# Category-conditioned layer followed by a mixture of experts

A Trainium2 kernel in raw Bass, and a series of changes to it. Each change is traced through the code, then its result is given.

The kernel multiplies each chunk of tokens by a weight matrix chosen by its category, adds a bias, stores the rows in `h_rows`, routes tokens to experts, and then runs each expert's two matrix products, adds the scaled results to gathered rows of `x` and writes them to `out`. Most fp32 operands are split into a HI part, copied mainly by the scalar engine, and a LO part, subtracted by the vector engine, and the tensor engine sums the HI and LO products in PSUM. The first product of each expert is a seven-product block scheme over `w1s` and `xes`; the quarter of step 0 is a plain block product in `first_quarter`. The sync and gpsimd engines load weights into `stage`, gather rows and store results. Semaphore counts alone order the engines, and several SBUF tensors share bytes with tensors from an earlier phase, such as `early_rows` with `w2s`.

## The inputs

The reference program's inputs, by name, type and shape:

~~~text
x: float32 [4, 1024, 512]
itok_B_0_63: int32 [4]
L0_cond_W: float32 [64, 512, 512]
L0_cond_b: float32 [64, 512]
L0_ffn_Wr: float32 [512, 8]
L0_ffn_W1: float32 [8, 512, 2048]
L0_ffn_W2: float32 [8, 2048, 512]
~~~

## The kernel

This version passes the check below. Parts that the changes do not touch are left out, as marked.

~~~python
import concourse.bass as bass
from concourse import mybir
from contextlib import ExitStack
def moe_kernel(nc, x, x_t, cat, cond_w, cond_wt, cond_b, cond_br, w_r, w_1, w_2, out, h_rows):
    f32, f32r = mybir.dt.float32, mybir.dt.float32r
    bf16, f16, u32 = mybir.dt.bfloat16, mybir.dt.float16, mybir.dt.uint32
    ALU = mybir.AluOpType
    ACTF = mybir.ActivationFunctionType
    AX = mybir.AxisListType
    P = 128
    TOKENS, D = x.shape
    E = w_r.shape[1]
    F = w_1.shape[2]
    CATS = cond_w.shape[0]
    BATCH = cat.shape[1]
    CAP = TOKENS // E
    DK = D // P
    CH = 512
    TPC = CH // P
    NCH = TOKENS // CH
    NT = TOKENS // P
    CPB = NCH // BATCH
    SB = CAP // P
    FT = F // P
    QF = CH // P
    QN = F // CH
    HB = 2 * QF
    HI, LO = 0, 1
    TPB = TPC * CPB
    G = 32
    M_TURN = [4, 8, 13, 18]
    M_SUM = [5, 10, 13, 18]
    ROUTE = [6, 11, 15, 20]
    CHOOSE = [8, 13, 18, 23]
    PLACE = [10, 15, 20, 25]
    FILL = [13, 18, 23, 27]
    SPLIT_X = [None, None, (3, 4), (6, 7), (12, 14), (16, 17), (21, 22), (22, 24)]
    SPLIT_W = [None, (4, 4, 5, 5), (11, 11, 12, 13), (16, 17, 18, 19)]
    KEEP_FIRST = 12
    LATE = 4
    EARLY = TOKENS - LATE * P
    BY_TILE = NT - 2 * TPC
    SPLIT_W1 = {NT - 9: 0, NT - 8: 3}
    FIRST_ORDER = (0, 3)
    NEXT_ORDER = (1, 0, 2, 3)
    TW = CH // 2
# ... lines 47 to 49 left out
    GROUPS = (2, 2, 2, 1)
    P1, P2, P3, P4 = (A11, B11), (A12, B21), (S4, B22), (A22, T4)
    P5, P6, P7 = (S1, T1), (S2, T2), (S3, T3)
    EVENTS = 10
    P5A, P5B, P6A, P2B, P7A, P3A, P7B, P3B, P4A, P4B = range(1, EVENTS + 1)
    FIRST_EVENTS = HB // 2
    Q = 4
    SKIP = 2 * TOKENS
    HALF = TOKENS // 2
    LOWER = 8192.0
    G = 32
    NG = CAP // G
    NQ = P // G
    ctx = ExitStack()
    with ctx:
        def sb(name, shape, dt):
            return ctx.enter_context(nc.sbuf_tensor(name, shape, dt))
        def sem(name):
            return ctx.enter_context(nc.semaphore(name))
        stage = sb("stage", [P, 4, DK, CH], f32)
        with nc.sbuf_tensor("x_more", [P, 2, DK, CH], f32) as x_more:
# ... lines 71 to 74 left out
        with nc.sbuf_tensor("early_rows", [P, SB, D], f32) as early_rows, \
                nc.sbuf_tensor("late_rest", [P, LATE, D], f32) as late_rest:
            pass
        w2s = sb("w2_split", [P, 2, 2, DK, CH], f32r)
        with nc.sbuf_tensor("xt_first", [P, 2, DK, CH], f32), \
                nc.sbuf_tensor("late_parts", [P, 3, LATE, D], bf16) as late_parts:
            pass
        with nc.sbuf_tensor("w1_sums", [P, 4, 2, TW], f32) as w1_sums, \
                nc.sbuf_tensor("x_split0", [P, 2, GROUPS[0], 2, TW], f32r) as x_split0, \
                nc.sbuf_tensor("x_split1", [P, 2, GROUPS[1], 2, TW], f32r) as x_split1, \
                nc.sbuf_tensor("x_split2", [P, 2, GROUPS[2], 2, TW], f32r) as x_split2, \
                nc.sbuf_tensor("h_first", [P, QF, 2, CH], f32), \
                nc.sbuf_tensor("first_x_sums", [P, 4, 2, TW], f32) as first_x_sums, \
                nc.sbuf_tensor("first_b12", [P, 2, 2, TW], f32r) as first_b12:
# ... lines 89 to 95 left out
        with nc.sbuf_tensor("turned", [P, DK, CH], f32) as turned:
# ... lines 97 to 147 left out
        y_ps = ctx.enter_context(nc.psum_tensor("y_ps", [P, SB, D], f32))
        acc_ps = ctx.enter_context(nc.psum_tensor("acc_ps", [P, 2, CH], f32))
        tp_ps = ctx.enter_context(nc.psum_tensor("tp_ps", [P, 2, CH], f32))
        bank_pairs = [[acc_ps[:, 0, :], acc_ps[:, 1, :]], [tp_ps[:, 1, :], tp_ps[:, 0, :]]]
        def upper(u):
            return bank_pairs[u % 2]
        def lower(u):
            return bank_pairs[1 - u % 2]
        LEFT, RIGHT = slice(0, TW), slice(TW, CH)
        cond_ps = [acc_ps[:, 0, :], acc_ps[:, 1, :], tp_ps[:, 1, :]]
        def cond_bank(n):
            return y_ps[:, 3, :] if n == TPC - 1 else cond_ps[n if n < TPC else (n - TPC) % 3]
# ... lines 160 to 242 left out
        A_LOADS = [BATCH, BATCH - 1, 1, 2]
# ... lines 244 to 249 left out
        def w1_sum(n):
            return w1_sums[:, n, :, :]
        def w1_raw(fh, kh, slot):
            return stage[:, slot, 2 * kh:2 * kh + 2, fh * TW:(fh + 1) * TW]
        def w1_group(grp, slot):
            if grp == 0:
                return stage[:, slot, :, 0:TW]
            if grp == 3:
                return w1_raw(1, 1, slot)
            return w1_sums[:, 2 * (grp - 1):2 * grp, :, :].rearrange("p b k n -> p (b k) n")
        def x_raw(kh, th):
            return turned[:, 2 * kh:2 * kh + 2, th * TW:(th + 1) * TW]
        def x_group(grp):
            if grp == 0:
                return turned[:, :, 0:TW]
            if grp == 3:
                return x_raw(1, 1)
            return x_sums[:, 2 * (grp - 1):2 * grp, :, :].rearrange("p b k n -> p (b k) n")
        def split_part(tiles, grp, part):
            return tiles[grp][:, part, :, :, :].rearrange("p b k n -> p (b k) n")
        def first_a21(part):
            return w1s[A21[0]][:, part, A21[1], :, :]
        def first_x(block, part):
            return first_b12[:, part, :, :] if block == B12 else xes[block[0]][:, part, block[1], :, :]
        def steps(i, u, per):
            return i * (QN * per) + u * per
        def since(i, u, per):
            return steps(i, u - 1, per)
        def event(i, u, n):
            return steps(i, u, EVENTS) + (FIRST_EVENTS - EVENTS) + n
        x_v = x.rearrange("(e t p) d -> p e t d", p=P, t=BATCH)
        h_v = h_rows.rearrange("(c t p) d -> p c t d", p=P, t=TPC)
        block = ctx.enter_context(nc.Block(no_gpsimd_drain=True))
        @block.sync
        def _(sp):
            def load_w1(e, q, slot):
                sp.dma_start(stage[:, slot, :, :],
                             w1_v[:, bass.ds(e, 1), :, q * CH:(q + 1) * CH].rearrange("p o k f -> p (o k) f")
                             ).then_inc(s_stage[slot], 16)
            def load_w2(n, slot):
                sp.dma_start(stage[:, 2 + slot, :, :],
                             w2_v[:, bass.ds(n, 1), :, :].rearrange("p o k d -> p (o k) d")
                             ).then_inc(s_stage[2 + slot], 16)
            sp.dma_start(cat_sb[0:1, :], cat).then_inc(s_cat, 16)
            sp.wait_ge(s_cat, 16)
            def load_cat(b):
                return sp.value_load(cat_sb[0:1, b:b + 1])
            cats = [load_cat(0)]
            def cond_view(b):
                return cond_w[bass.ds(cats[b], 1), :, :].rearrange("o (k p) h -> p (o k) h", p=P)
            for k in range(DK):
                if k >= 1:
                    sp.dma_start(stage[:, 2, k, :], xt_v[:, k, 0:CH]).then_inc(s_x0[k], 16)
                sp.dma_start(stage[:, 1, k, :], cond_view(0)[:, k, :]).then_inc(s_w0[k], 16)
            def load_cond_wt(b):
                sp.dma_start(stage[:, 0, :, :], cond_wt[bass.ds(cats[b], 1), :, :].rearrange(
                    "o (p k) d -> p (o k) d", p=P)).then_inc(s_stage[0], 16)
            def load_xt(c):
                sp.dma_start(x_in[c % 4], xt_v[:, :, c * CH:(c + 1) * CH]).then_inc(s_xin[c % 4], 16)
            def load_bias_rows(b):
                sp.dma_start(b_rows[:, b, :], cond_br[bass.ds(cats[b], 1), :].to_broadcast([P, D])
                             ).then_inc(s_brow[b], 16)
            load_xt(1)
            load_bias_rows(0)
            load_cond_wt(0)
            cats += [load_cat(b) for b in range(1, BATCH)]
            sp.wait_ge(s_wr0, 1)
            sp.dma_start(wr32[:, :, 0:E], w_r.rearrange("(p k) e -> p k e", p=P)).then_inc(s_const, 16)
# ... lines 318 to 320 left out
            def load_next_xt(c):
                sp.wait_ge(s_xlo, DK + 2 * (c - 4))
                sp.wait_ge(s_lt, c - 3)
                load_xt(c)
            load_xt(2)
            sp.wait_ge(s_wlo, DK)
            sp.dma_start(stage[:, 1, :, :], cond_view(1)).then_inc(s_stage[1], 16)
            load_xt(3)
            sp.wait_ge(s_turn, 1)
            load_cond_wt(1)
            load_bias_rows(1)
            def load_cond(b):
                sp.wait_ge(s_wlo, DK * b)
                sp.dma_start(stage[:, 1, :, :], cond_view(b)).then_inc(s_stage[1], 16)
                load_bias_rows(b)
            load_next_xt(4)
# ... lines 337 to 347 left out
            load_w2(0, 0)
            sp.wait_ge(s_turn, BATCH)
            load_w1(0, 0, 0)
            sp.wait_ge(s_wlo, DK * BATCH)
            load_w1(0, 1, 1)
            sp.wait_ge(s_xlo, DK + 2 * (NCH - 3))
            sp.wait_ge(s_lt, NCH - 2)
            load_w2(1, 1)
            for n in range(BY_TILE, NT):
                c, t = n // TPC, n % TPC
                sp.wait_ge(s_accf, n + 1)
                sp.dma_start(h_v[:, c, t, :], rows[:, c % 2, t, :]).then_inc(s_hmid if n < NT - LATE else s_hlast, 16)
            def load_x_rows(e):
                sp.dma_start(b_rows[:, :, :], x_v[:, bass.ds(e, 1), :, :].rearrange("p o t d -> p (o t) d")
                             ).then_inc(s_xrow, 16)
            def next_w1(i, u):
                sp.wait_ge(s_w1lo, steps(i, u + 2, len(GROUPS)))
                load_w1(i + (u + 3) // QN, (u + 3) % QN, (u + 3) % 2)
            def next_w2(i, u):
                sp.wait_ge(s_w2lo, steps(i, u + 1, 2))
                load_w2(i * QN + u + 2, u % 2)
            for s in range(SB):
                sp.wait_ge(s_hg[s], 16)
            sp.wait_ge(s_w1lo, len(GROUPS))
            load_w1(0, 2, 0)
            sp.wait_ge(s_accf, NT)
            load_x_rows(0)
            with sp.Fori(0, E - 1) as i:
                for u in range(QN):
                    next_w1(i, u)
                    next_w2(i, u)
                sp.wait_ge(s_drop, i * (16 * BATCH) + 16 * BATCH)
                load_x_rows(i + 1)
            next_w1(E - 1, 0)
# ... lines 382 to 412 left out
            def store_chunk(c):
                pool.wait_ge(s_accf, TPC * (c + 1))
                pool.dma_start(h_v[:, c, :, :], rows[:, c % 2, :, :]).then_inc(s_hst[c % 2], 16)
# ... lines 416 to 443 left out
            def gather_early():
                for s in range(SB):
                    pool.indirect_dma_start(
                        out=early_rows[:, s, :], out_offset=None, in_=h_rows[0:EARLY, :],
                        in_offset=bass.IndirectOffsetOnAxis(ap=tok_all[:, 0, s:s + 1], axis=0),
                        bounds_check=EARLY - 1, oob_is_err=False).then_inc(s_hg[s], 16)
            def gather_x(e):
                for s in range(SB):
                    pool.indirect_dma_start(
                        out=rows[:, 1, s, :], out_offset=None, in_=x,
                        in_offset=bass.IndirectOffsetOnAxis(ap=tok_all[:, e, s:s + 1], axis=0),
                        bounds_check=TOKENS - 1, oob_is_err=False).then_inc(s_xg, 16)
            def gather_quarters(e, part):
                for t in range(part * NG // 2, (part + 1) * NG // 2):
                    pool.indirect_dma_start(
                        out=h_quart[:, t * P:(t + 1) * P], out_offset=None, in_=h_parts,
                        in_offset=bass.IndirectOffsetOnAxis(ap=idx_all[:, e, t:t + 1], axis=0),
                        bounds_check=NQ * TOKENS - 1, oob_is_err=False).then_inc(s_hq, 16)
# ... lines 462 to 469 left out
            def put_rows(e, s):
                pool.wait_ge(s_y, SB * (e + 1) + s + 1)
                pool.indirect_dma_start(
                    out=out, out_offset=bass.IndirectOffsetOnAxis(ap=put_all[:, e, s:s + 1], axis=0),
                    in_=rows[:, 1, s, :], in_offset=None,
                    bounds_check=TOKENS - 1, oob_is_err=False).then_inc(s_put, 16)
# ... lines 476 to 519 left out
        def _(act):
            def split_xt(c, h):
                act.wait_ge(s_xin[c % 4], 16 * (c // 4 + (c % 4 > 0)))
                if c >= 4:
                    act.wait_ge(s_acc, TPC * (c - 3))
                ks = slice(2 * h, 2 * h + 2)
                nc.scalar.activation(xts[:, c % 4, HI, ks, :], x_in[c % 4][:, ks, :], ACTF.Copy
                                     ).then_inc(s_xhi, 1)
            def split_first(k):
                act.wait_ge(s_x0[k], 16)
                nc.scalar.activation(xts[:, 0, HI, k, :], stage[:, 2, k, :], ACTF.Copy).then_inc(s_xhi, 1)
            def split_cond(b, k):
                if b == 0:
# ... lines 533 to 535 left out
                if b >= 2:
                    act.wait_ge(s_acc, TPC * CPB * (b - 1))
                cols = slice(0, CH // 2 if (b, k) == (0, 0) else CH)
                nc.scalar.activation(w2s[:, b % 2, HI, k, cols], stage[:, 1, k, cols], ACTF.Copy
                                     ).then_inc(s_whi, 1)
            def copy_turned(b):
                act.wait_ge(s_turn, b + 1)
                if b >= 1:
                    act.wait_ge(s_m, b)
                nc.scalar.activation(m_rows[:, :], turn_ps, ACTF.Copy).then_inc(s_turnc, 1)
            def copy_logits(b):
                act.wait_ge(s_mcopy, b + 1)
                act.wait_ge(s_lt, CPB * (b + 1))
                nc.scalar.activation(logits_t[:, :, :].rearrange("p c n -> p (c n)"), logits_ps, ACTF.Identity,
                                     bias=bias_g[:, b:b + 1]).then_inc(s_ltc, 1)
            def copy_slots():
                act.wait_ge(s_tab, BATCH)
                nc.scalar.activation(slots[:, :], slots_ps, ACTF.Copy).then_inc(s_slots, 1)
            def exps(b):
                act.wait_ge(s_diff, b + 1)
                nc.scalar.activation(expo[:, :, :], diff[:, :, :], ACTF.Exp).then_inc(s_exp, 1)
            def split_w1(i, u, grp):
                slot = (u + 1) % 2
                act.wait_ge(s_stage[slot], steps(i, 0, 8) + 16 * (A_LOADS[slot] + (u + 1) // 2 + 1))
                if grp in (1, 2):
                    act.wait_ge(s_comb, since(i, u + 1, 4) + 2 * grp)
                nc.scalar.activation(split_part(w1s, grp, HI), w1_group(grp, slot), ACTF.Copy
                                     ).then_inc(s_w1hi, 1)
            def split_w2(i, u, half):
                slot = u % 2
                act.wait_ge(s_stage[2 + slot], steps(i, 0, 8) + 16 * (A_LOADS[2 + slot] + u // 2 + 1))
                ks = slice(2 * half, 2 * half + 2)
                nc.scalar.activation(w2s[:, slot, HI, ks, :], stage[:, 2 + slot, ks, :], ACTF.Copy
                                     ).then_inc(s_w2hi, 1)
            act.dma_start(stage[:, 2, 0, :], xt_v[:, 0, 0:CH]).then_inc(s_x0[0], 16)
            for k in range(DK):
                split_first(k)
# ... lines 573 to 582 left out
                for c in range(2, NCH):
                    for h in range(2):
                        if SPLIT_X[c][h] == n:
                            split_xt(c, h)
                for b in range(1, BATCH):
                    for k in range(DK):
                        if SPLIT_W[b][k] == n:
                            split_cond(b, k)
                if n == FILL[-1]:
                    copy_slots()
                if n in SPLIT_W1:
                    if SPLIT_W1[n] == 3:
                        act.wait_ge(s_lt, NCH)
                        act.wait_ge(s_xlo, DK + 2 * (NCH - 1))
                    split_w1(0, -1, SPLIT_W1[n])
            nc.scalar.activation(first_a21(HI), w1_raw(1, 0, 0), ACTF.Copy).then_inc(s_w1hi, 2)
            def late_first(i):
                act.wait_ge(s_accf, NT - LATE + i + 1)
                nc.scalar.activation(late_parts[:, 0, i, :], rows[:, 1, TPC - LATE + i, :], ACTF.Copy
                                     ).then_inc(s_part[0], 1)
            def late_second(i):
                act.wait_ge(s_rest, i + 1)
                nc.scalar.activation(late_parts[:, 1, i, :], late_rest[:, i, :], ACTF.Copy
                                     ).then_inc(s_part[1], 1)
            for i in range(LATE):
                late_first(i)
                late_second(i)
            def first_hi(block, source):
                nc.scalar.activation(first_x(block, HI), source, ACTF.Copy).then_inc(s_x0hi, 1)
            def copy_first(i, u, pair):
                act.wait_ge(s_accf, steps(i, u, QF) + NT - 1 + pair)
                nc.scalar.activation(upper(u)[pair][:, LEFT], lower(u)[pair][:, LEFT], ACTF.Copy).then_inc(s_copied, 1)
            def hold_fifth(i, u, pair):
                if u > 1:
                    act.wait_ge(s_add, since(i, u, 4) - 1 + pair)
                nc.scalar.activation(held[pair], lower(u)[pair][:, RIGHT], ACTF.Copy).then_inc(s_copied, 1)
            def relu(i, u, tile):
                nc.scalar.activation(hts[:, (u % 2) * QF + tile, HI, :], (upper(u) + lower(u))[tile], ACTF.Relu).then_inc(s_hhi, 1)
            def split_x(i, grp):
                act.wait_ge(s_tp, steps(i, 0, 1) + 2 * DK)
                if grp in (1, 2):
                    act.wait_ge(s_tcomb, steps(i, 0, 1) + 2 * grp)
                act.wait_ge(s_prod, event(i, QN - 1, (P2B, P2B, P4B, P3B)[grp]))
                nc.scalar.activation(split_part(xes, grp, HI), x_group(grp), ACTF.Copy).then_inc(s_xehi, 1)
            def relus_and_w1(i, u, more):
                new = more and u == QN - 1
                if more:
                    act.wait_ge(s_prod, event(i, u, P2B))
                    split_w1(i, u, 0)
                    split_w1(i, u, 1)
                act.wait_ge(s_prod, event(i, u, P3A))
                relu(i, u, 0)
                act.wait_ge(s_prod, event(i, u, P3B))
                relu(i, u, 1)
                if new:
                    split_x(i, 0)
                    split_x(i, 1)
                elif more and u > 1:
                    split_w1(i, u, 2)
                act.wait_ge(s_prod, event(i, u, P4A))
                relu(i, u, 2)
                act.wait_ge(s_prod, event(i, u, P4B))
                relu(i, u, 3)
                if new or u == 1:
                    split_w1(i, u, 2)
                if more:
                    split_w1(i, u, 3)
                if new:
                    split_x(i, 2)
                    split_x(i, 3)
            act.wait_ge(s_tp, 2)
            first_hi(B11, y_ps[:, 0:2, LEFT])
            nc.scalar.activation(x_raw(0, 1), y_ps[:, 0:2, RIGHT], ACTF.Copy).then_inc(s_x0c, 1)
            act.wait_ge(s_tp, DK)
            first_hi(B21, y_ps[:, 2:4, LEFT])
            nc.scalar.activation(x_raw(1, 1), y_ps[:, 2:4, RIGHT], ACTF.Copy).then_inc(s_x0r, 1)
            act.wait_ge(s_x0c, 1)
            first_hi(B12, x_raw(0, 1))
            act.wait_ge(s_x0r, 1)
            first_hi(B22, x_raw(1, 1))
            for n, (block, sums) in enumerate(((T1, 1), (T2, 3), (T3, 3), (T4, 4))):
                act.wait_ge(s_x0t, sums)
                first_hi(block, first_x_sums[:, n, :, :])
            split_w1(0, 0, 1)
            act.wait_ge(s_prod, 1)
            relu(0, 0, 0)
            act.wait_ge(s_prod, 2)
            split_w1(0, 0, 0)
            for tile in range(1, QF):
                act.wait_ge(s_prod, tile + 1)
                relu(0, 0, tile)
            split_w1(0, 0, 2)
            split_w1(0, 0, 3)
            def copies(i, u):
                act.wait_ge(s_prod, event(i, u, P5A))
                copy_first(i, u, 0)
                hold_fifth(i, u, 0)
                act.wait_ge(s_prod, event(i, u, P5B))
                copy_first(i, u, 1)
                hold_fifth(i, u, 1)
            def step(i, u, last=False):
                copies(i, u)
                for half in range(2):
                    split_w2(i, u, half)
                relus_and_w1(i, u, not last)
            copies(0, 1)
            for half in range(2):
                split_w2(0, 0, half)
            act.wait_ge(s_x0lo, 8)
            relus_and_w1(0, 1, True)
            for half in range(2):
                split_w2(0, 1, half)
            with act.Fori(0, E - 1) as i:
                for u in range(2, QN + 2):
                    step(i, u)
            for u in range(2, QN):
                step(E - 1, u, u == QN - 1)
        @block.vector
        def _(dve):
            chained = [0]
            def then(ins):
                chained[0] += 1
                ins.then_inc(s_dve, 1)
                dve.wait_ge(s_dve, chained[0])
            def split_xt(c, h):
                dve.wait_ge(s_xhi, DK + 2 * (c - 1) + h + 1)
                ks = slice(2 * h, 2 * h + 2)
                nc.vector.tensor_tensor(xts[:, c % 4, LO, ks, :], x_in[c % 4][:, ks, :],
                                        xts[:, c % 4, HI, ks, :].bitcast(f32), ALU.subtract).then_inc(s_xlo, 1)
            def split_first(k):
                dve.wait_ge(s_xhi, k + 1)
                nc.vector.tensor_tensor(xts[:, 0, LO, k, :], stage[:, 2, k, :],
                                        xts[:, 0, HI, k, :].bitcast(f32), ALU.subtract).then_inc(s_xlo, 1)
            def split_cond(b, k):
                dve.wait_ge(s_whi, DK * b + k + 1)
                nc.vector.tensor_tensor(w2s[:, b % 2, LO, k, :], stage[:, 1, k, :],
                                        w2s[:, b % 2, HI, k, :].bitcast(f32), ALU.subtract).then_inc(s_wlo, 1)
# ... lines 720 to 726 left out
            def store_h(c, t):
                n = TPC * c + t
                if t == 0 and c >= 2:
                    dve.wait_ge(s_hst[c % 2], 16 * (c // 2))
                dve.wait_ge(s_acc, n + 1)
                if n % (TPC * CPB) == 0:
                    dve.wait_ge(s_brow[c // CPB], 16)
                nc.vector.tensor_tensor(rows[:, c % 2, t, :], cond_bank(n), b_rows[:, c // CPB, :],
                                        ALU.add).then_inc(s_accf, 1)
            def wide(v):
                return v.unsqueeze(2).to_broadcast([P, TPB, E])
# ... lines 738 to 795 left out
            def late_remainder(i):
                dve.wait_ge(s_part[0], i + 1)
                nc.vector.tensor_tensor(late_rest[:, i, :], rows[:, 1, TPC - LATE + i, :], late_parts[:, 0, i, :],
                                        ALU.subtract).then_inc(s_rest, 1)
            def late_third(i):
                dve.wait_ge(s_part[1], i + 1)
                dve.wait_ge(s_rest, i + 1)
                nc.vector.tensor_tensor(late_parts[:, 2, i, :], late_rest[:, i, :], late_parts[:, 1, i, :],
                                        ALU.subtract).then_inc(s_part[2], 1)
            def split_w1(i, u, grp):
                nth = FIRST_ORDER.index(grp) if u < 0 else NEXT_ORDER.index(grp) if u == 0 else grp
                dve.wait_ge(s_w1hi, steps(i, u + 1, len(GROUPS)) + nth + 1)
                nc.vector.tensor_tensor(split_part(w1s, grp, LO), w1_group(grp, (u + 1) % 2),
                                        split_part(w1s, grp, HI).bitcast(f32), ALU.subtract).then_inc(s_w1lo, 1)
            def split_a21():
                dve.wait_ge(s_w1hi, len(GROUPS))
                nc.vector.tensor_tensor(first_a21(LO), w1_raw(1, 0, 0), first_a21(HI).bitcast(f32), ALU.subtract
                                        ).then_inc(s_w1lo, 2)
            def split_w2(i, u, half):
                dve.wait_ge(s_w2hi, steps(i, u, 2) + half + 1)
                slot, ks = u % 2, slice(2 * half, 2 * half + 2)
                nc.vector.tensor_tensor(w2s[:, slot, LO, ks, :], stage[:, 2 + slot, ks, :],
                                        w2s[:, slot, HI, ks, :].bitcast(f32), ALU.subtract).then_inc(s_w2lo, 1)
# ... lines 819 to 840 left out
            def spread_quarters():
                dve.wait_ge(s_spread, 1)
                nc.vector.tensor_scalar(idx_all[:, :, :].rearrange("p e (s q) -> p q e s", q=NQ), idx_ps, -float(NQ),
                                        part[:, 0:1], ALU.mult, ALU.add).then_inc(s_quart, 1)
# ... lines 845 to 849 left out
            def first_half():
                dve.wait_ge(s_w0[0], 16)
                nc.vector.tensor_copy(w2s[:, 0, HI, 0, CH // 2:], stage[:, 1, 0, CH // 2:]).then_inc(s_whalf, 1)
                dve.wait_ge(s_whalf, 1)
            for k in range(DK):
# ... lines 855 to 889 left out
            split_a21()
            def first_lo(block, source, count):
                dve.wait_ge(s_x0hi, count)
                nc.vector.tensor_tensor(first_x(block, LO), source, first_x(block, HI).bitcast(f32), ALU.subtract
                                        ).then_inc(s_x0lo, 1)
            def first_sum(n, left, right):
                nc.vector.tensor_tensor(first_x_sums[:, n, :, :], left, right, ALU.subtract).then_inc(s_x0t, 1)
            def add_fifth(u, pair):
                nc.vector.tensor_tensor(upper(u)[pair][:, RIGHT], lower(u)[pair][:, LEFT], held[pair], ALU.add
                                        ).then_inc(s_add, 1)
            def end_fourth(u, pair):
                nc.vector.tensor_tensor(lower(u)[pair][:, RIGHT], lower(u)[pair][:, LEFT], held[pair], ALU.add
                                        ).then_inc(s_add, 1)
            def hidden_lo(i, u, tile):
                dve.wait_ge(s_hhi, steps(i, u, QF) + tile + 1)
                at = (u % 2) * QF + tile
                nc.vector.scalar_tensor_tensor(hts[:, at, LO, :], (upper(u) + lower(u))[tile], 0.0, hts[:, at, HI, :].bitcast(f32),
                                               ALU.max, ALU.subtract).then_inc(s_accf, 1)
            h_blocks = h_quart.rearrange("p (t j b) -> p b t j", b=DK, j=G)
            def transpose_chunk(k):
                nc.vector.transpose(turned[:, k, :].rearrange("p (t j) -> p t j", j=G), h_blocks[:, k, :, :]
                                    ).then_inc(s_tp, 1)
            def split_x(i, grp):
                dve.wait_ge(s_xehi, steps(i, 0, 1) + grp + 1)
                nc.vector.tensor_tensor(split_part(xes, grp, LO), x_group(grp), split_part(xes, grp, HI).bitcast(f32),
                                        ALU.subtract).then_inc(s_xelo, 1)
            def take_scale(i):
                dve.wait_ge(s_y, steps(i, 0, 1) + SB)
                nc.vector.tensor_copy(p_cur[:, :], p_all[:, bass.ds(i, 1), :].rearrange("p o s -> p (o s)")
                                      ).then_inc(s_pcur, 1)
                dve.wait_ge(s_pcur, i + 1)
                dve.wait_ge(s_xg, i * 64 + 64)
            def finish(i, s):
                dve.wait_ge(s_f2, steps(i, 0, 1) + s + 1)
                nc.vector.scalar_tensor_tensor(rows[:, 1, s, :], y_ps[:, s, :], p_cur[:, s:s + 1],
                                               rows[:, 1, s, :], ALU.mult, ALU.add).then_inc(s_y, 1)
            def add_fifths(i, u):
                dve.wait_ge(s_copied, since(i, u, 4) + 2)
                dve.wait_ge(s_prod, event(i, u, P6A))
                add_fifth(u, 0)
                dve.wait_ge(s_copied, since(i, u, 4) + 4)
                dve.wait_ge(s_prod, event(i, u, P2B))
                add_fifth(u, 1)
            def second_step():
                add_fifths(0, 1)
                dve.wait_ge(s_prod, event(0, 1, P7A))
                end_fourth(1, 0)
                split_w2(0, 0, 0)
                dve.wait_ge(s_prod, event(0, 1, P7B))
                end_fourth(1, 1)
                split_w2(0, 0, 1)
                split_w1(0, 1, 0)
                for tile in range(QF):
                    hidden_lo(0, 1, tile)
                for grp in range(1, len(GROUPS)):
                    split_w1(0, 1, grp)
                for half in range(2):
                    split_w2(0, 1, half)
            def step(i, u, last=False):
                new, done = u == QN - 1 and not last, u == QN
                for half in range(2):
                    split_w2(i, u, half)
                add_fifths(i, u)
                if done:
                    take_scale(i)
                    finish(i, 0)
                if not last:
                    split_w1(i, u, 0)
                    split_w1(i, u, 1)
                dve.wait_ge(s_prod, event(i, u, P7A))
                end_fourth(u, 0)
                hidden_lo(i, u, 0)
                dve.wait_ge(s_prod, event(i, u, P7B))
                end_fourth(u, 1)
                if done:
                    finish(i, 1)
                hidden_lo(i, u, 1)
                if new:
                    split_x(i, 0)
                    split_x(i, 1)
                elif not last:
                    split_w1(i, u, 2)
                if done:
                    finish(i, 2)
                hidden_lo(i, u, 2)
                hidden_lo(i, u, 3)
                if new:
                    split_w1(i, u, 2)
                if not last:
                    split_w1(i, u, 3)
                if new:
                    split_x(i, 2)
                    split_x(i, 3)
                if done:
                    finish(i, 3)
            dve.wait_ge(s_x0c, 1)
            first_lo(B11, y_ps[:, 0:2, LEFT], 1)
            dve.wait_ge(s_x0r, 1)
            first_lo(B21, y_ps[:, 2:4, LEFT], 2)
            first_lo(B12, x_raw(0, 1), 3)
            first_lo(B22, x_raw(1, 1), 4)
            first_sum(0, x_raw(0, 1), y_ps[:, 0:2, LEFT])
            first_sum(2, y_ps[:, 2:4, RIGHT], x_raw(0, 1))
            dve.wait_ge(s_x0t, 1)
            first_sum(1, x_raw(1, 1), first_x_sums[:, 0, :, :])
            first_lo(T1, first_x_sums[:, 0, :, :], 5)
            dve.wait_ge(s_x0t, 3)
            first_sum(3, y_ps[:, 2:4, LEFT], first_x_sums[:, 1, :, :])
            for n, block in enumerate((T2, T3, T4)):
                first_lo(block, first_x_sums[:, n + 1, :, :], 6 + n)
            hidden_lo(0, 0, 0)
            split_w1(0, 0, 1)
            split_w1(0, 0, 0)
            for tile in range(1, QF):
                hidden_lo(0, 0, tile)
            for grp in range(2, len(GROUPS)):
                split_w1(0, 0, grp)
            dve.wait_ge(s_x0lo, 8)
            dve.wait_ge(s_x0t, 4)
            dve.sem_inc(s_y, SB)
            dve.sem_inc(s_xelo, 1)
            second_step()
            make_tables()
            dve.wait_ge(s_idx, 1)
            with dve.Fori(0, E - 1) as i:
                for u in range(2, QN + 2):
                    if u == QN - 1:
                        for k in (2, 3):
                            transpose_chunk(k)
                    step(i, u)
                    if u == QN - 2:
                        dve.wait_ge(s_hq, i * (16 * NG) + 16 * NG)
# ... lines 1022 to 1030 left out
        def _(pe):
            PARTS = ((HI, HI), (HI, LO), (LO, HI))
            def m_turn(b):
                pe.wait_ge(s_stage[0], 16 * (b + 1))
                if b == 0:
                    pe.wait_ge(s_const, 16 * (BATCH + 1))
                    pe.wait_ge(s_wr0, 2)
                    pe.wait_ge(s_accf, TPC)
                else:
                    pe.wait_ge(s_mcopy, b)
# ... lines 1041 to 1050 left out
            def m_sum(b):
                pe.wait_ge(s_turnc, b + 1)
                nc.tensor.transpose(m_ps, m_rows[:, :], ident[:, :]).then_inc(s_m, 1)
# ... lines 1054 to 1093 left out
            def open_table():
                nc.tensor.matmul(slots_ps, ones[:, :], zeros[:, 0:P], start=True, stop=False)
            def turn_table():
                pe.wait_ge(s_slots, 1)
                nc.tensor.transpose(table_ps.rearrange("p s e q -> p (s e q)"), slots[:, :], ident[:, :]
                                    ).then_inc(s_tab, 1)
# ... lines 1100 to 1134 left out
            def spread_all():
                for q in range(NQ):
                    last = nc.tensor.matmul(idx_ps[:, q, :, :].rearrange("p e s -> p (e s)"),
                                            spread_w[:, q, :, :].rearrange("p a g -> p (a g)"),
                                            tok_n[:, :, :].rearrange("p e s -> p (e s)"), start=True, stop=True)
                last.then_inc(s_spread, 1)
            def keep_warm(times):
                for _ in range(times):
                    nc.tensor.matmul(acc_ps[:, 1, :], ones[:, :], zeros[:, :], start=True, stop=True)
# ... lines 1144 to 1167 left out
            def by_block(rows_of_tile, k):
                return rows_of_tile.rearrange("p (r b) -> p b r", b=DK)[:, k, :]
# ... lines 1170 to 1185 left out
            def add_early(s):
                pe.wait_ge(s_hg[s], 16)
                for k in range(DK):
                    nc.tensor.matmul(y_ps[:, k, s * P:(s + 1) * P], by_block(early_rows[:, s, :], k), ident[:, :],
                                     start=(s == 0), stop=False, is_transpose=True, skip_group_check=True)
# ... lines 1191 to 1199 left out
            WITH_HIGH = ((HI, HI), (LO, HI))
            WITH_LOW = ((HI, LO),)
            def multiply(operands, out, pair, passes=WITH_HIGH + WITH_LOW, start=False):
                (wg, wb), (xg, xb) = operands
                f = slice(pair * P, (pair + 1) * P)
# ... lines 1205 to 1209 left out
                return last
            def times_block(tile, kh, th, passes):
                fh, pair = tile // 2, tile % 2
                wg, wb = ((A11, A12), (A21, A22))[fh][kh]
                block = ((B11, B12), (B21, B22))[kh][th]
                f = slice(pair * P, (pair + 1) * P)
                out = (upper(0) + lower(0))[tile][:, (LEFT, RIGHT)[th]]
                for k in range(2):
                    for w, a in passes:
                        last = nc.tensor.matmul(out, w1s[wg][:, w, wb, k, f], first_x(block, a)[:, k, :],
                                                start=(kh == 0 and th == 0 and k == 0 and (w, a) == (HI, HI)),
                                                stop=True, skip_group_check=True)
                return last
            def first_quarter():
                pe.wait_ge(s_accf, NT)
                pe.wait_ge(s_w1lo, 2)
                pe.wait_ge(s_quart, 1)
                for kh in range(2):
                    pe.wait_ge(s_x0hi, kh + 1)
                    for tile in range(QF):
                        if tile == 2:
                            pe.wait_ge(s_w1lo, len(GROUPS))
                        times_block(tile, kh, 0, WITH_HIGH)
                for kh in range(2):
                    pe.wait_ge(s_x0lo, kh + 1)
                    for tile in range(QF):
                        times_block(tile, kh, 0, WITH_LOW)
                pe.wait_ge(s_x0lo, 4)
                for tile in range(QF):
                    times_block(tile, 0, 1, WITH_HIGH + WITH_LOW)
                    times_block(tile, 1, 1, WITH_HIGH + WITH_LOW).then_inc(s_prod, 1)
            def wait_first_x(u, n):
                if u == 1:
                    pe.wait_ge(s_x0lo, n)
            def wait_x(i, u, grp):
                if u == QN:
                    pe.wait_ge(s_xelo, steps(i, 0, 1) + grp + 2)
            def first_and_fifth(i, u):
                pe.wait_ge(s_w1lo, steps(i, u, len(GROUPS)) + (2 if u == 1 else 1))
                wait_x(i, u, 0)
                pe.wait_ge(s_accf, steps(i, u, QF) + NT - 3)
                multiply(P1, lower(u)[0][:, LEFT], 0, start=True)
                pe.wait_ge(s_w1lo, steps(i, u, len(GROUPS)) + 2)
                wait_x(i, u, 1)
                wait_first_x(u, 5)
                multiply(P5, lower(u)[0][:, RIGHT], 0).then_inc(s_prod, 1)
                pe.wait_ge(s_accf, steps(i, u, QF) + NT - 2)
                multiply(P1, lower(u)[1][:, LEFT], 1, start=True)
                multiply(P5, lower(u)[1][:, RIGHT], 1).then_inc(s_prod, 1)
            def second_and_sixth(i, u):
                pe.wait_ge(s_copied, since(i, u, 4) + 2)
                wait_first_x(u, 6)
                multiply(P2, upper(u)[0][:, LEFT], 0)
                multiply(P6, lower(u)[0][:, LEFT], 0).then_inc(s_prod, 1)
                pe.wait_ge(s_copied, since(i, u, 4) + 4)
                multiply(P6, lower(u)[1][:, LEFT], 1)
                multiply(P2, upper(u)[1][:, LEFT], 1).then_inc(s_prod, 1)
            def seventh_and_third(i, u):
                pe.wait_ge(s_w1lo, steps(i, u, len(GROUPS)) + 3)
                wait_x(i, u, 2)
                wait_first_x(u, 7)
                pe.wait_ge(s_add, since(i, u, 4) + 1)
                multiply(P7, lower(u)[0][:, LEFT], 0).then_inc(s_prod, 1)
                wait_x(i, u, 3)
                multiply(P3, upper(u)[0][:, RIGHT], 0).then_inc(s_prod, 1)
                pe.wait_ge(s_add, since(i, u, 4) + 2)
                multiply(P7, lower(u)[1][:, LEFT], 1).then_inc(s_prod, 1)
                multiply(P3, upper(u)[1][:, RIGHT], 1).then_inc(s_prod, 1)
            def fourth(i, u):
                pe.wait_ge(s_w1lo, steps(i, u, len(GROUPS)) + 4)
                wait_first_x(u, 8)
                pe.wait_ge(s_add, since(i, u, 4) + 3)
                multiply(P4, lower(u)[0][:, LEFT], 0).then_inc(s_prod, 1)
                pe.wait_ge(s_add, since(i, u, 4) + 4)
                multiply(P4, lower(u)[1][:, LEFT], 1).then_inc(s_prod, 1)
            def second_product(i, q, s):
                first, last_q = q % QN == 0, q % QN == QN - 1
                if first:
                    pe.wait_ge(s_y, steps(i, q, 1) + s + 1)
                if s == 0:
                    pe.wait_ge(s_w2lo, steps(i, q + 1, 2))
                    pe.wait_ge(s_accf, steps(i, q + 1, QF) + NT)
                for jj in range(QF):
                    for a, w in PARTS:
# ... lines 1294 to 1299 left out
            def step(i, u):
                first_and_fifth(i, u)
                second_product(i, u - 1, 0)
                second_and_sixth(i, u)
                second_product(i, u - 1, 1)
                seventh_and_third(i, u)
                second_product(i, u - 1, 2)
                fourth(i, u)
                second_product(i, u - 1, 3)
# ... lines 1309 to 1322 left out
def kernel(**inputs):
# ... lines 1324 to 1326 left out
    def blocks_last(a):
        a = np.asarray(a)
        return np.swapaxes(a.reshape(*a.shape[:-1], -1, 128), -1, -2).reshape(a.shape)
# ... lines 1330 to 1345 left out
    args = [nc.dram_tensor(n, a.shape, mybir.dt.from_np(a.dtype), kind="ExternalInput").ap()
            for n, a in arrays.items()]
    out = nc.dram_tensor("out", x.shape, mybir.dt.float32, kind="ExternalOutput").ap()
    h_rows = nc.dram_tensor("h_rows", x.shape, mybir.dt.float32).ap()
# ... lines 1350 to 1353 left out
~~~

## The check

Each version is built for the chip and then run in the instruction-level simulator with its race detector on. The run must end, and the outputs must be finite and agree with the reference within bounds. A version can fail by a data race (a PSUM bank conflict among them), a semaphore race, a deadlock, NaN or inf, wrong values, a read of memory that it has not written, or a refusal by the build. The simulator fills memory that was never written with NaN and refuses most reads of bytes that still belong to an earlier tile.

## Change 1, to the kernel above

~~~diff
--- before.py
+++ after.py
@@ -989,21 +989,23 @@
             first_lo(B12, x_raw(0, 1), 3)
             first_lo(B22, x_raw(1, 1), 4)
             first_sum(0, x_raw(0, 1), y_ps[:, 0:2, LEFT])
+            split_w1(0, 0, 1)
             first_sum(2, y_ps[:, 2:4, RIGHT], x_raw(0, 1))
+            first_lo(T1, first_x_sums[:, 0, :, :], 5)
             dve.wait_ge(s_x0t, 1)
             first_sum(1, x_raw(1, 1), first_x_sums[:, 0, :, :])
-            first_lo(T1, first_x_sums[:, 0, :, :], 5)
+            hidden_lo(0, 0, 0)
             dve.wait_ge(s_x0t, 3)
             first_sum(3, y_ps[:, 2:4, LEFT], first_x_sums[:, 1, :, :])
-            for n, block in enumerate((T2, T3, T4)):
-                first_lo(block, first_x_sums[:, n + 1, :, :], 6 + n)
-            hidden_lo(0, 0, 0)
-            split_w1(0, 0, 1)
             split_w1(0, 0, 0)
-            for tile in range(1, QF):
-                hidden_lo(0, 0, tile)
-            for grp in range(2, len(GROUPS)):
-                split_w1(0, 0, grp)
+            hidden_lo(0, 0, 1)
+            first_lo(T2, first_x_sums[:, 1, :, :], 6)
+            hidden_lo(0, 0, 2)
+            first_lo(T3, first_x_sums[:, 2, :, :], 7)
+            hidden_lo(0, 0, 3)
+            split_w1(0, 0, 2)
+            first_lo(T4, first_x_sums[:, 3, :, :], 8)
+            split_w1(0, 0, 3)
             dve.wait_ge(s_x0lo, 8)
             dve.wait_ge(s_x0t, 4)
             dve.sem_inc(s_y, SB)
~~~

The change interleaves the vector engine's first-step calls, so that split_w1, first_lo, first_sum and hidden_lo alternate instead of running in separate runs. Two things are to be checked: whether the T1 to T4 s_x0lo counts still match the blocks the tensor engine awaits, and whether the scalar engine can raise s_w1hi for split_w1(0, 0, 1) with only the s_x0t increments issued before it.

On the vector engine `first_lo` still runs in the order B11, B21, B12, B22, T1, T2, T3, T4, so `s_x0lo` reads 5, 6, 7 and 8 as T1 to T4 are split. The tensor engine's `wait_first_x` asks for 5 before P5 (T1), 6 before P6 (T2), 7 before P7 (T3) and 8 before P4 (T4). These counts match.

The vector engine's `split_w1(0, 0, 1)` has `nth` 0 and waits for `s_w1hi` at 4 + 0 + 1 = 5. Groups 0 and 3 of `SPLIT_W1` gave 1 each and `first_a21(HI)` gave 2, so 4 stand. The fifth is the scalar engine's `split_w1(0, 0, 1)`, which sits behind its loop over T1 to T4.

That loop passes T1 at `s_x0t` 1 and then waits for 3 before T2. Only `first_sum(0, ...)` has run; `first_sum(2, ...)` and `first_sum(1, ...)`, the second and third increments, stand behind the vector engine's parked wait. The scalar engine has 1 of 3, the vector engine 4 of 5, both queues are in order, and neither moves.

Verdict: it deadlocks.

Result: the version deadlocked.

~~~text
DeadlockException: Deadlock detected!
simulate(): machine quiescent with 24 timeline(s) still parked — deadlock:
  core 0 I-1479: parked on SemWait { wait: SyncWait { sync_type: semaphore, id: 154, ant_name: Some("first_x_sums_done"), wait_mode: sem_ge_imm, wait_value: Some(3), wait_reg: None }, receive_overhead_ns: 8 }
  core 0 I-1481: parked on DeviceAcquire { device: Engine { engine: Activation, component: WAIT_STAGE }, role: OTHER, parts: DeviceParts { mask: 65535, mode: 0 } }
  core 0 I-1483: parked on DeviceAcquire { device: Engine { engine: Activation, component: WAIT_STAGE }, role: OTHER, parts: DeviceParts { mask: 65535, mode: 0 } }
  core 0 I-1485: parked on DeviceAcquire { device: Engine { engine: Activation, component: WAIT_STAGE }, role: OTHER, parts: DeviceParts { mask: 65535, mode: 0 } }
[cut]
~~~

## Change 2, to the kernel above

~~~diff
--- before.py
+++ after.py
@@ -923,21 +923,22 @@
                 dve.wait_ge(s_f2, steps(i, 0, 1) + s + 1)
                 nc.vector.scalar_tensor_tensor(rows[:, 1, s, :], y_ps[:, s, :], p_cur[:, s:s + 1],
                                                rows[:, 1, s, :], ALU.mult, ALU.add).then_inc(s_y, 1)
+            def add_fifth_of(i, u, pair):
+                dve.wait_ge(s_copied, since(i, u, 4) + 2 + 2 * pair)
+                dve.wait_ge(s_prod, event(i, u, (P6A, P2B)[pair]))
+                add_fifth(u, pair)
             def add_fifths(i, u):
-                dve.wait_ge(s_copied, since(i, u, 4) + 2)
-                dve.wait_ge(s_prod, event(i, u, P6A))
-                add_fifth(u, 0)
-                dve.wait_ge(s_copied, since(i, u, 4) + 4)
-                dve.wait_ge(s_prod, event(i, u, P2B))
-                add_fifth(u, 1)
+                for pair in range(2):
+                    add_fifth_of(i, u, pair)
             def second_step():
-                add_fifths(0, 1)
+                add_fifth_of(0, 1, 0)
+                split_w2(0, 0, 0)
+                add_fifth_of(0, 1, 1)
+                split_w2(0, 0, 1)
                 dve.wait_ge(s_prod, event(0, 1, P7A))
                 end_fourth(1, 0)
-                split_w2(0, 0, 0)
                 dve.wait_ge(s_prod, event(0, 1, P7B))
                 end_fourth(1, 1)
-                split_w2(0, 0, 1)
                 split_w1(0, 1, 0)
                 for tile in range(QF):
                     hidden_lo(0, 1, tile)
~~~

The change factors add_fifth_of out of add_fifths and, in second_step, places one split_w2(0, 0, half) call after each add_fifth_of call, ahead of end_fourth. Two things are to be checked: whether the scalar engine can raise s_w2hi for split_w2(0, 0, 0) without the second s_add increment, and whether add_fifth_of awaits the same s_copied and s_prod counts for each pair as before.

`add_fifth_of(0, 1, 0)` waits for `s_prod` at `event(0, 1, P6A)` = 10 - 6 + 3 = 7, and `split_w2(0, 0, 0)` after it waits for `s_w2hi` 1. The scalar engine raises that after `copies(0, 1)`, which needs `s_prod` 5 and 6, both below 7, and `s_accf` NT + 3 and NT + 4, given by `hidden_lo(0, 0, 2)` and `hidden_lo(0, 0, 3)` ahead of `second_step`. `hold_fifth` asks for `s_add` only `if u > 1`, and `u` is 1. The scalar `split_w2` then needs only `s_stage[2]`, from `load_w2(0, 0)`, which the sync engine issues ahead of its wait for `s_accf` NT. One `s_add` increment is enough.

Pair 0 awaits `s_copied` 0 + 2 + 0 = 2 and P6A; pair 1 awaits 0 + 2 + 2 = 4 and P2B, which is `s_prod` 8. The removed lines named 2 with P6A and 4 with P2B. In `second_and_sixth` only `s_copied` 4 stands between those two increments, and `copies` supplies it. The old order held both `split_w2` calls behind the wait for P7A and passed, so the tensor engine reaches P6A and P2B of this step without `s_w2lo` 2. `second_product` still waits for `s_w2lo` 2, both halves, before it reads `w2s`.

Verdict: it passes the check.

Result: the version passed the check.

## Change 3, on top of change 2

~~~diff
--- before.py
+++ after.py
@@ -290,7 +290,10 @@
                 sp.dma_start(stage[:, 2 + slot, :, :],
                              w2_v[:, bass.ds(n, 1), :, :].rearrange("p o k d -> p (o k) d")
                              ).then_inc(s_stage[2 + slot], 16)
+            def load_first_x(k):
+                sp.dma_start(stage[:, 2, k, :], xt_v[:, k, 0:CH]).then_inc(s_x0[k], 16)
             sp.dma_start(cat_sb[0:1, :], cat).then_inc(s_cat, 16)
+            load_first_x(1)
             sp.wait_ge(s_cat, 16)
             def load_cat(b):
                 return sp.value_load(cat_sb[0:1, b:b + 1])
@@ -298,8 +301,8 @@
             def cond_view(b):
                 return cond_w[bass.ds(cats[b], 1), :, :].rearrange("o (k p) h -> p (o k) h", p=P)
             for k in range(DK):
-                if k >= 1:
-                    sp.dma_start(stage[:, 2, k, :], xt_v[:, k, 0:CH]).then_inc(s_x0[k], 16)
+                if k >= 2:
+                    load_first_x(k)
                 sp.dma_start(stage[:, 1, k, :], cond_view(0)[:, k, :]).then_inc(s_w0[k], 16)
             def load_cond_wt(b):
                 sp.dma_start(stage[:, 0, :, :], cond_wt[bass.ds(cats[b], 1), :, :].rearrange(
@@ -595,6 +598,10 @@
                         act.wait_ge(s_lt, NCH)
                         act.wait_ge(s_xlo, DK + 2 * (NCH - 1))
                     split_w1(0, -1, SPLIT_W1[n])
+                if n == NT - 7:
+                    act.wait_ge(s_acc, TPC * CPB * (BATCH - 1))
+                    for half in range(2):
+                        split_w2(0, 0, half)
             nc.scalar.activation(first_a21(HI), w1_raw(1, 0, 0), ACTF.Copy).then_inc(s_w1hi, 2)
             def late_first(i):
                 act.wait_ge(s_accf, NT - LATE + i + 1)
@@ -660,34 +667,39 @@
             first_hi(B12, x_raw(0, 1))
             act.wait_ge(s_x0r, 1)
             first_hi(B22, x_raw(1, 1))
-            for n, (block, sums) in enumerate(((T1, 1), (T2, 3), (T3, 3), (T4, 4))):
-                act.wait_ge(s_x0t, sums)
-                first_hi(block, first_x_sums[:, n, :, :])
             split_w1(0, 0, 1)
+            act.wait_ge(s_x0t, 1)
+            first_hi(T1, first_x_sums[:, 0, :, :])
             act.wait_ge(s_prod, 1)
             relu(0, 0, 0)
             act.wait_ge(s_prod, 2)
             split_w1(0, 0, 0)
-            for tile in range(1, QF):
-                act.wait_ge(s_prod, tile + 1)
-                relu(0, 0, tile)
+            relu(0, 0, 1)
+            act.wait_ge(s_x0t, 3)
+            first_hi(T2, first_x_sums[:, 1, :, :])
+            act.wait_ge(s_prod, 3)
+            relu(0, 0, 2)
+            first_hi(T3, first_x_sums[:, 2, :, :])
+            act.wait_ge(s_prod, 4)
+            relu(0, 0, 3)
             split_w1(0, 0, 2)
-            split_w1(0, 0, 3)
+            def copy_and_hold(i, u, pair):
+                act.wait_ge(s_prod, event(i, u, (P5A, P5B)[pair]))
+                copy_first(i, u, pair)
+                hold_fifth(i, u, pair)
             def copies(i, u):
-                act.wait_ge(s_prod, event(i, u, P5A))
-                copy_first(i, u, 0)
-                hold_fifth(i, u, 0)
-                act.wait_ge(s_prod, event(i, u, P5B))
-                copy_first(i, u, 1)
-                hold_fifth(i, u, 1)
+                for pair in range(2):
+                    copy_and_hold(i, u, pair)
             def step(i, u, last=False):
                 copies(i, u)
                 for half in range(2):
                     split_w2(i, u, half)
                 relus_and_w1(i, u, not last)
-            copies(0, 1)
-            for half in range(2):
-                split_w2(0, 0, half)
+            copy_and_hold(0, 1, 0)
+            act.wait_ge(s_x0t, 4)
+            first_hi(T4, first_x_sums[:, 3, :, :])
+            copy_and_hold(0, 1, 1)
+            split_w1(0, 0, 3)
             act.wait_ge(s_x0lo, 8)
             relus_and_w1(0, 1, True)
             for half in range(2):
@@ -990,21 +1002,23 @@
             first_lo(B12, x_raw(0, 1), 3)
             first_lo(B22, x_raw(1, 1), 4)
             first_sum(0, x_raw(0, 1), y_ps[:, 0:2, LEFT])
+            split_w1(0, 0, 1)
             first_sum(2, y_ps[:, 2:4, RIGHT], x_raw(0, 1))
+            first_lo(T1, first_x_sums[:, 0, :, :], 5)
             dve.wait_ge(s_x0t, 1)
             first_sum(1, x_raw(1, 1), first_x_sums[:, 0, :, :])
-            first_lo(T1, first_x_sums[:, 0, :, :], 5)
+            hidden_lo(0, 0, 0)
             dve.wait_ge(s_x0t, 3)
             first_sum(3, y_ps[:, 2:4, LEFT], first_x_sums[:, 1, :, :])
-            for n, block in enumerate((T2, T3, T4)):
-                first_lo(block, first_x_sums[:, n + 1, :, :], 6 + n)
-            hidden_lo(0, 0, 0)
-            split_w1(0, 0, 1)
             split_w1(0, 0, 0)
-            for tile in range(1, QF):
-                hidden_lo(0, 0, tile)
-            for grp in range(2, len(GROUPS)):
-                split_w1(0, 0, grp)
+            hidden_lo(0, 0, 1)
+            first_lo(T2, first_x_sums[:, 1, :, :], 6)
+            hidden_lo(0, 0, 2)
+            first_lo(T3, first_x_sums[:, 2, :, :], 7)
+            hidden_lo(0, 0, 3)
+            split_w1(0, 0, 2)
+            first_lo(T4, first_x_sums[:, 3, :, :], 8)
+            split_w1(0, 0, 3)
             dve.wait_ge(s_x0lo, 8)
             dve.wait_ge(s_x0t, 4)
             dve.sem_inc(s_y, SB)
@@ -1231,14 +1245,15 @@
                         if tile == 2:
                             pe.wait_ge(s_w1lo, len(GROUPS))
                         times_block(tile, kh, 0, WITH_HIGH)
-                for kh in range(2):
-                    pe.wait_ge(s_x0lo, kh + 1)
-                    for tile in range(QF):
-                        times_block(tile, kh, 0, WITH_LOW)
-                pe.wait_ge(s_x0lo, 4)
-                for tile in range(QF):
-                    times_block(tile, 0, 1, WITH_HIGH + WITH_LOW)
-                    times_block(tile, 1, 1, WITH_HIGH + WITH_LOW).then_inc(s_prod, 1)
+                for tiles in ((0, 1), (2, 3)):
+                    for kh in range(2):
+                        pe.wait_ge(s_x0lo, kh + 1)
+                        for tile in tiles:
+                            times_block(tile, kh, 0, WITH_LOW)
+                    pe.wait_ge(s_x0lo, 4)
+                    for tile in tiles:
+                        times_block(tile, 0, 1, WITH_HIGH + WITH_LOW)
+                        times_block(tile, 1, 1, WITH_HIGH + WITH_LOW).then_inc(s_prod, 1)
             def wait_first_x(u, n):
                 if u == 1:
                     pe.wait_ge(s_x0lo, n)
~~~

The change issues one x load earlier, moves split_w2(0, 0, half) on the scalar engine to n == NT - 7, and interleaves the first steps' calls on three engines. Two things are to be checked: whether first_hi(T4), placed after copy_and_hold(0, 1, 0), closes no cycle of waits, and whether w2s[:, 0, HI] stays intact until second_product reads it, writes through early_rows included.

`copy_and_hold(0, 1, 0)` waits for `s_prod` 5 and `s_accf` NT + 3. The fifth `s_prod` needs `s_w1lo` 6, `s_accf` NT + 1 and `s_x0lo` 5, from `split_w1(0, 0, 1)`, `split_w1(0, 0, 0)`, `hidden_lo(0, 0, 0)` and `first_lo(T1, ...)`. These, `hidden_lo(0, 0, 2)` and `first_sum(3, ...)`, the fourth `s_x0t`, all precede `first_lo(T4, ...)` on the vector engine. No cycle closes there.

`early_rows` is opened and closed just before `w2s` is allocated, so the two share bytes: 4 * 512 * 4 = 8192 per partition, exactly `w2s[:, 0, HI, :, :]`. The gpsimd engine writes them through `early_rows`; `gather_early` fills it from `h_rows[0:EARLY, :]`, and `add_early` reads it. The moved `split_w2` calls wait for `s_stage[2]`, a load, and for `s_acc` at `TPC * CPB * (BATCH - 1)`, which is 24 of 32 tiles. Neither counts a gpsimd write. Tile `NT - LATE - 1` of `h_rows`, below `EARLY`, is stored only once `s_accf` reaches 28.

So the HI writes and the gpsimd engine's memset of `early_rows` are unordered on the same bytes. With HI written first, `second_product` multiplies by token rows in place of weights.

Verdict: it fails with a data race.

Result: the version failed with a data race.

~~~text
RaceCondition: Single-core race (core 0)
WRITE(w2_split) without proper synchronization with prior op WRITE(early_rows) which is Pool instruction #29, but this WRITE is only synchronized with Pool instructions through #22.
Prior Instruction I-326 :  PL Memset wait:S[acc_full]>=24 out=[dt.float32@early_rows_set:[[2048, 128], [1, 2048]]] mode=Const constant=0  update:S[early_rows_zeroed]++1
Current Instruction I-1449 : ACT Activation wait:S[stage2_full]>=32 out=[dt.float32r@w2_split_set:[[8192, 128], [1, 1024]]] in=[dt.float32@stage_set+4096:[[8192, 128], [1, 1024]], 0, 1, 0] func=ActivationFunctionType.Copy  update:S[w2_hi_done]++1
~~~

## Change 4, to the kernel above

~~~diff
--- before.py
+++ after.py
@@ -668,18 +668,22 @@
             relu(0, 0, 0)
             act.wait_ge(s_prod, 2)
             split_w1(0, 0, 0)
-            for tile in range(1, QF):
-                act.wait_ge(s_prod, tile + 1)
-                relu(0, 0, tile)
+            relu(0, 0, 1)
+            act.wait_ge(s_x0t, 3)
+            first_hi(T2, first_x_sums[:, 1, :, :])
+            act.wait_ge(s_prod, 3)
+            relu(0, 0, 2)
+            first_hi(T3, first_x_sums[:, 2, :, :])
+            act.wait_ge(s_prod, 4)
+            relu(0, 0, 3)
             split_w1(0, 0, 2)
-            split_w1(0, 0, 3)
+            def copy_and_hold(i, u, pair):
+                act.wait_ge(s_prod, event(i, u, (P5A, P5B)[pair]))
+                copy_first(i, u, pair)
+                hold_fifth(i, u, pair)
             def copies(i, u):
-                act.wait_ge(s_prod, event(i, u, P5A))
-                copy_first(i, u, 0)
-                hold_fifth(i, u, 0)
-                act.wait_ge(s_prod, event(i, u, P5B))
-                copy_first(i, u, 1)
-                hold_fifth(i, u, 1)
+                for pair in range(2):
+                    copy_and_hold(i, u, pair)
             def step(i, u, last=False):
                 copies(i, u)
                 for half in range(2):
~~~

On the scalar engine, the change places first_hi calls for T2 and T3 between relus, factors out copy_and_hold, and takes out split_w1(0, 0, 3), leaving the earlier first_hi loop. Two things are to be checked: whether w1s group 3's HI part and its s_w1hi count are produced before split_w1(0, 0, 3) on the vector engine, and whether every T2 and T3 HI write is ordered against its readers.

`s_w1hi` stands at 4 after `first_a21(HI)`, and the scalar engine's groups 1, 0 and 2 of step 0 bring it to 7. The vector engine's `split_w1(0, 0, 3)` waits for 4 + 3 + 1 = 8. The next increment is `split_w1(0, 1, 0)`, which writes group 0, so group 3's HI part is never made for step 0. That is a fault, but this call stands behind `hidden_lo(0, 0, 3)`, which needs `relu(0, 0, 3)`, queued after the new `first_hi` calls. Those are met first.

The kept loop already writes T2's HI part; its increment, the sixth of `s_x0hi`, lets `first_lo(T2, ...)` read it. The new `first_hi(T2, ...)` writes the same bytes again. Ahead of it stand waits for `s_x0t` up to 4, which cover `first_sum(3, ...)`, the vector instruction just before that read, and for `s_prod` 2, from `first_quarter`, which needs `s_x0lo` at most 4. T2's LO is the sixth.

Nothing shows the read has ended, so the write races with it. The copy has the same source, so this race alone would not change a chip's values; the missing group is a separate fault.

Verdict: it fails with a data race.

Result: the version failed with a data race.

~~~text
RaceCondition: Single-core race (core 0)
WRITE(x_split1) without proper synchronization with prior op READ(x_split1) which is DVE instruction #214, but this WRITE is only synchronized with DVE instructions through #213.
Prior Instruction I-2295 : DVE TensorTensor wait:S[first_x_hi_done]>=6 out=[dt.float32r@x_split1_set+1536:[[2048, 128], [1, 512]]] in=[dt.float32@first_x_sums_set+512:[[2048, 128], [1, 512]], dt.float32@x_split1_set+512:[[2048, 128], [1, 512]]] op=AluOpType.subtract  update:S[first_x_lo_done]++1
Current Instruction I-1494 : ACT Activation wait:S[first_x_sums_done]>=3 out=[dt.float32r@x_split1_set+512:[[2048, 128], [1, 512]]] in=[dt.float32@first_x_sums_set+512:[[2048, 128], [1, 512]], 0, 1, 0] func=ActivationFunctionType.Copy  update:S[first_x_hi_done]++1
~~~

## Change 5, to the kernel above

~~~diff
--- before.py
+++ after.py
@@ -290,7 +290,10 @@
                 sp.dma_start(stage[:, 2 + slot, :, :],
                              w2_v[:, bass.ds(n, 1), :, :].rearrange("p o k d -> p (o k) d")
                              ).then_inc(s_stage[2 + slot], 16)
+            def load_first_x(k):
+                sp.dma_start(stage[:, 2, k, :], xt_v[:, k, 0:CH]).then_inc(s_x0[k], 16)
             sp.dma_start(cat_sb[0:1, :], cat).then_inc(s_cat, 16)
+            load_first_x(1)
             sp.wait_ge(s_cat, 16)
             def load_cat(b):
                 return sp.value_load(cat_sb[0:1, b:b + 1])
~~~

The change defines load_first_x and calls it for k = 1 before the s_cat wait, leaving the loop of first loads as it was. Two things are to be checked: whether s_x0[1] at 16 means that no DMA into stage[:, 2, 1, :] is outstanding when split_first(1) reads it, and whether stage[:, 2, 1, :] is reused by later loads only after all its first-load writes have landed.

`load_first_x(1)` starts a DMA into `stage[:, 2, 1, :]` that adds 16 to `s_x0[1]`, and the loop's `if k >= 1:` starts the same transfer for k = 1, so the total is 32. Between them stands `sp.wait_ge(s_cat, 16)`, which counts the load of `cat`; the sync engine does not await `s_x0[1]`. The Trainium skill's page "DMA: Bandwidth & Descriptors" says that two DMAs on one engine and queue are not ordered in their writes, and that only a wait on the first one's completion semaphore orders them. Two writes of the same 128 x 512 floats race.

The bytes are equal, but the count alone misleads too. Each DMA adds 1 from each of 16 engines, so by this count alone eight engines done with both could give 16 while the other eight have landed nothing, and `split_first(1)` passes at 16 while the second load may still be outstanding.

`load_w2(0, 0)` reuses the slot behind `load_next_xt(4)`, whose `s_xlo` wait counts `split_first` reads. The second write is already unordered when it is issued.

Verdict: it fails with a data race.

Result: the version failed with a data race.

~~~text
RaceCondition: Single-core race (core 0)
WRITE(stage) without proper synchronization with prior op WRITE(stage) that updates first_xt_block1 to 16, but this WRITE only waited on first_xt_block1 >= 0. Both are SDMA packets (numbered per (queue, engine) ring, over the whole run, in the order their producers registered them): prior is packets on HWDGE queue of SP (qSPDynamicHW) engines 0,1,2,3,4,5,6,7,8,9,10,11,12,13,14,15 (#1 on engine 0); current is packets on HWDGE queue of SP (qSPDynamicHW) engines 0,1,2,3,4,5,6,7,8,9,10,11,12,13,14,15 (#3 on engine 0): same ring (engine 0), but no packet from #1 up to (not including) #3 carries DMB [cut]
[cut]
~~~
